# A change to a kernel

A Trainium2 kernel in raw Bass. Each change is traced through the code before it is run; then its result is given, and at the end why.

## The inputs

From the reference program:

~~~python
kernel_name = 'mk_lm_tower_d2_tok_ids512_r4_d45d56'
~~~

The reference program's inputs, by name, type and shape:

~~~text
x: int32 [16, 128]
L0_tok_E: float32 [30522, 128]
L0_tok_Wq: float32 [128, 16]
L0_tok_bq: float32 [16]
L0_tok_Wk: float32 [128, 16]
L0_tok_bk: float32 [16]
L0_tok_Wv: float32 [128, 16]
L0_tok_bv: float32 [16]
L0_tok_Wo: float32 [128, 128]
L0_tok_bo: float32 [128]
L0_tok_ln_g: float32 [128]
L0_tok_ln_b: float32 [128]
L0_tok_W1: float32 [128, 512]
L0_tok_b1: float32 [512]
L0_tok_W2: float32 [512, 128]
L0_tok_b2: float32 [128]
L0_attn_ip_w: float32 [128, 128]
L0_attn_ip_b: float32 [128]
L0_attn_fw_ln_g: float32 [2, 128]
L0_attn_fw_ln_b: float32 [2, 128]
L0_attn_fw_slow_w: float32 [2, 1544, 128]
L0_attn_fw_out_w: float32 [2, 128, 512]
L0_attn_ff_ln_g: float32 [128]
L0_attn_ff_ln_b: float32 [128]
L0_attn_ff_w1: float32 [512, 128]
L0_attn_ff_b1: float32 [512]
L0_attn_ff_w2: float32 [128, 512]
L0_attn_ff_b2: float32 [128]
L0_ffn_ln_in_g: float32 [128]
L0_ffn_ln_in_b: float32 [128]
L0_ffn_router_w: float32 [128, 16]
L0_ffn_router_b: float32 [16]
L0_ffn_ew1: float32 [16, 128, 512]
L0_ffn_eb1: float32 [16, 512]
L0_ffn_ew2: float32 [16, 512, 128]
L0_ffn_eb2: float32 [16, 128]
L0_ffn_sw1: float32 [128, 256]
L0_ffn_sb1: float32 [256]
L0_ffn_sw2: float32 [256, 128]
L0_ffn_sb2: float32 [128]
L0_ffn_ff_ln_g: float32 [128]
L0_ffn_ff_ln_b: float32 [128]
L0_ffn_ff_w1: float32 [128, 512]
L0_ffn_ff_b1: float32 [512]
L0_ffn_ff_w2: float32 [512, 128]
L0_ffn_ff_b2: float32 [128]
L1_attn_in_proj_w: float32 [3, 512, 128]
L1_attn_conv_w: float32 [3, 256, 4]
L1_attn_conv_b: float32 [3, 256]
L1_attn_x_proj_w: float32 [3, 64, 256]
L1_attn_dt_proj_w: float32 [3, 256, 32]
L1_attn_dt_proj_b: float32 [3, 256]
L1_attn_A_log: float32 [3, 256, 16]
L1_attn_D_param: float32 [3, 256]
L1_attn_out_proj_w: float32 [3, 128, 256]
L1_attn_ln_g: float32 [3, 128]
L1_attn_ln_b: float32 [3, 128]
L1_attn_lstm_w_ih: float32 [2, 256, 128]
L1_attn_lstm_w_hh: float32 [2, 256, 64]
L1_attn_lstm_b_ih: float32 [2, 256]
L1_attn_lstm_b_hh: float32 [2, 256]
L1_attn_fusion_w: float32 [128, 256]
L1_attn_fusion_b: float32 [128]
L1_ffn_gate_w: float32 [64, 128]
L1_ffn_w1: float32 [64, 128, 64]
L1_ffn_w3: float32 [64, 128, 64]
L1_ffn_w2: float32 [64, 64, 128]
L1_ffn_sw1: float32 [128, 128]
L1_ffn_sw3: float32 [128, 128]
L1_ffn_sw2: float32 [128, 128]
~~~

## The kernel

This version passes the check below. Parts that the changes do not touch are left out, as marked.

~~~python
import numpy as np
from contextlib import ExitStack
import concourse.bass as bass
from concourse import mybir
from concourse.bass import ds
FP32 = mybir.dt.float32
BF16 = mybir.dt.bfloat16
U32 = mybir.dt.uint32
ALU = mybir.AluOpType
ACT = mybir.ActivationFunctionType
AX = mybir.AxisListType
P = 128
# ... lines 13 to 30 left out
        last = nc.vector.bn_stats(stats[:, j, :], psum[:, j, :])
# ... lines 32 to 35 left out
        last = nc.vector.bn_aggr(moments[:, j, :], stats[:, j, :])
# ... lines 37 to 65 left out
def norm_scale(nc, act, dst, src, gain_bias, s, k):
    for g in range(GROUPS):
        act.wait_ge(s["xT_mm"], GROUPS * k + g + 1)
        if gain_bias is None:
            last = nc.scalar.activation(dst(g), src(g), ACT.Copy)
# ... lines 71 to 73 left out
def token_stage(nc, io, m, weights):
    LAYERS, DH, HEADS = 4, 16, 8
# ... lines 76 to 83 left out
    with ExitStack() as mem:
# ... lines 85 to 106 left out
        A = [m.bank[2 * g] for g in range(GROUPS)]
# ... lines 108 to 118 left out
        with nc.Block() as block:
# ... lines 120 to 343 left out
            def _(pe):
# ... lines 345 to 375 left out
                def attended(it):
# ... lines 377 to 380 left out
                    nc.tensor.matmul(B[g], centre[:, :], hT[:, g, :], start=True, stop=False, skip_group_check=True)
                    pe.wait_ge(s["vn_done"], n)
                    for j in range(GS):
                        last = nc.tensor.matmul(B4[g][:, j, :], v[:, g, j, :], es[:, g, j, :], start=False, stop=(j == GS - 1), skip_group_check=True)
# ... lines 385 to 459 left out
def combine_ffn_stage(nc, io, m, x):
# ... lines 461 to 463 left out
    with ExitStack() as mem:
# ... lines 465 to 479 left out
        def seqs(g):
            return slice(GS * g, GS * (g + 1))
        with nc.Block() as block:
# ... lines 483 to 533 left out
                normed(GROUPS - 1)
                finish(GROUPS - 2)
                finish(GROUPS - 1)
                dve.wait_ge(s["down_done"], GROUPS)
            @block.tensor
            def _(pe):
                pe.wait_ge(s["w_in"], 96)
                for g in range(GROUPS):
                    pe.wait_ge(s["xh_done"], g + 1)
                    if g >= 2:
                        pe.wait_ge(s["xT_done"], g - 1)
                    for j in range(GS):
                        last = nc.tensor.transpose(turn_ps[g % 2][:, j, :], n["xh"][:, g, j, :], m.ident)
                    last.then_inc(s["xT_mm"], 1)
                    pe.wait_ge(s["xT_done"], g + 1)
                    for c in range(FC):
                        if g > 0:
                            pe.wait_ge(s["up_done"], FC * (g - 1) + c + 1)
                        nc.tensor.matmul(up_ps[c], w1[:, c * P:(c + 1) * P], xT[:, g, :], start=True, stop=True).then_inc(s["up_mm"], 1)
                    if g >= 2:
                        pe.wait_ge(s["down_done"], g - 1)
                    for c in range(FC):
                        pe.wait_ge(s["up_done"], FC * g + c + 1)
                        for j in range(GS):
                            if c == 0:
                                nc.tensor.matmul(down_ps[g % 2][:, j, :], m.ones_row[0:1, 0:P], b2[:, :], start=(j == 0), stop=False, skip_group_check=True)
                            last = nc.tensor.matmul(down_ps[g % 2][:, j, :], up[:, g % 2, c, j * P:(j + 1) * P], w2[:, c, :], start=False,
                                                    stop=(c == FC - 1), skip_group_check=True)
                    last.then_inc(s["down_mm"], 1)
    close_semaphores(nc, s)
def delta_rule_stage(nc, io, m, w):
    H, DH = 8, 64
    HH = H // 2
    BLK, NB = 32, 4
    LAG = 11
    SLOTS = 4
    LAYERS = 2
    ITEMS = LAYERS * BATCH
    FC = 4
    GROUP = P // (NB * H)
    s = open_semaphores(nc, "zeroed stats_done mom_done ln_done rstd_done pair_stats pair_mom pair_ln pair_rstd xh_done xT_mm hT_done qk_mm vb_mm mx_done sub_done "
                            "eb_done ebp_done beta_done exp_done sum_done rz_done norm_done turn_mm turned a_mm a_done pt_mm pt_done v_done "
                            "blocks_out blocks_in multiplied subtracted selected inv_done inv_out xt_in0 xt_in1 xt_in2 xt_in3 "
                            "bt_mm bt_done r_mm u_done u_mm o_mm o_done out_mm out_done "
                            "xf_done tf_mm tf_done up_mm up_done down_mm ffn_done")
    xt_in = [s["xt_in%d" % k] for k in range(SLOTS)]
    with ExitStack() as mem:
        def sb(name, shape, dt=FP32):
            return mem.enter_context(nc.sbuf_tensor("fw_" + name, shape, dt))
        causal = w["causal"]
        eps = sb("eps", [P, 1])
        stats, mom = sb("stats", [P, BATCH, 6]), sb("mom", [P, BATCH, 2])
        logv, rstd = sb("logv", [P, BATCH]), sb("rstd", [P, BATCH])
        pair_stats, pair_mom = sb("pair_stats", [P, 2, 6]), sb("pair_mom", [P, ITEMS, 2, 2])
        pair_log, pair_rstd = sb("pair_log", [P, 2]), sb("pair_rstd", [P, ITEMS, 2])
        xf, xfT, up = sb("xf", [P, D]), sb("xfT", [P, P]), sb("up", [P, FC, P])
        xh, hT = sb("xh", [P, D]), sb("hT", [P, P])
        mx, zs, rz = (sb(x, [P, 2, 2 * H]) for x in ("mx", "zs", "rz"))
        eb, beta = sb("eb", [P, H]), sb("beta", [P, 2, H])
        qk = sb("qk", [P, 2, 2 * H, DH])
        qkT = sb("qkT", [P, 2, HH, P])
        A = sb("A", [P, LAG, H, P])
        PT = sb("PT", [P, LAG, H, P])
        vb = sb("vb", [P, LAG, H, DH])
        XT = sb("XT", [P, SLOTS, H, P])
        nBT = sb("nBT", [P, H, (NB - 1) * BLK])
        U = sb("U", [P, H, DH])
        OT = sb("OT", [P, HH, P])
        Z = m.zeros[:, :].rearrange("p (k t c) -> p k t c", k=2, t=BLK)
        Y = sb("Y", [P, BLK, BLK])
        tmp = sb("tmp", [P, 256])
        misc, bv, RU, BT = m.bank[0], m.bank[3], m.bank[7], m.bank[6]
        xT_ps, beta_ps, out_ps = misc[:, 0:P], misc[:, P:P + H], misc[:, 2 * P:3 * P]
        qk_ps = m.psum[:, 1:3, :].rearrange("p n (h e) -> p (n h) e", h=H)
        S = [m.bank[4 + par][:, :].rearrange("p (j c) -> p j c", j=HH) for par in range(2)]
        bv8 = bv[:, :].rearrange("p (h e) -> p h e", h=H)
        RU8 = RU[:, :].rearrange("p (h e) -> p h e", h=H)
        BT4 = BT[:, :].rearrange("p (j c) -> p j c", j=HH)
        O4 = RU[:, :].rearrange("p (j c) -> p j c", j=HH)
        tf_ps, down_ps = m.bank[2][:, 0:P], m.bank[2][:, P:2 * P]
# ... lines 614 to 619 stand in the diff
            return 0 <= e < BATCH
        def again(j):
            return BATCH <= j < ITEMS
        def pairs_until(t):
            return t - LAG if t >= LAG + 1 else 0
        with nc.Block() as block:
            @block.sync
            def _(sp):
                sp.wait_ge(m.slots_zeroed, m.slots_zeroed_count)
                sp.wait_ge(s["zeroed"], 2)
                def extract(j):
                    sp.wait_ge(s["a_done"], j + 1)
                    for i in range(NB):
                        sp.dma_start(blocks[j, i].rearrange("h a b -> a h b"),
                                     A[BLK * i:BLK * (i + 1), j % LAG, :, BLK * i:BLK * (i + 1)]).then_inc(s["blocks_out"], 16)
                def load_problems(g):
                    sp.wait_ge(s["blocks_out"], 16 * NB * GROUP * (g + 1))
                    if g >= 2:
                        sp.wait_ge(s["inv_done"], g - 1)
                    sp.dma_start(Z[:, g % 2].rearrange("p t c -> p (t c)"),
                                 blocks[GROUP * g:GROUP * (g + 1)].rearrange("j i h a b -> (j i h) (a b)")).then_inc(s["blocks_in"], 16)
                def store_inverses(g):
                    sp.wait_ge(s["inv_done"], g + 1)
                    sp.dma_start(inverses[GROUP * g:GROUP * (g + 1)].rearrange("j i h b a -> (j i h) (b a)"),
                                 Y[:, :, :].rearrange("p b a -> p (b a)")).then_inc(s["inv_out"], 16)
                    sp.wait_ge(s["inv_out"], 16 * (g + 1))
                    for j in range(GROUP * g, GROUP * (g + 1)):
                        if j >= SLOTS:
                            sp.wait_ge(s["r_mm"], j - SLOTS + 1)
                            sp.wait_ge(s["bt_mm"], 2 * (j - SLOTS) + 2)
                        for i in range(NB):
                            sp.dma_start(XT[BLK * i:BLK * (i + 1), j % SLOTS, :, BLK * i:BLK * (i + 1)],
                                         inverses[j, i].rearrange("h b a -> b h a")).then_inc(xt_in[j % SLOTS], 16)
                stores_after = {7: 0}
                stores_after.update({GROUP * g + 6: g for g in range(1, ITEMS // GROUP - 1)})
                for j in range(ITEMS):
                    extract(j)
                    if j % GROUP == GROUP - 1:
                        load_problems(j // GROUP)
                    if j in stores_after:
                        store_inverses(stores_after[j])
                store_inverses(ITEMS // GROUP - 1)
            @block.gpsimd
            def _(pool):
                nc.gpsimd.memset(eps[:, :], EPS).then_inc(s["zeroed"], 1)
                nc.gpsimd.memset(XT[:, :, :, :], 0.0).then_inc(s["zeroed"], 1)
                steps = 0
                for g in range(ITEMS // GROUP):
                    pool.wait_ge(s["blocks_in"], 16 * (g + 1))
                    z = Z[:, g % 2]
                    for u in range(1, BLK - 1):
                        rows = BLK - 1 - u
                        part = tmp[:, 0:rows * u].rearrange("p (t c) -> p t c", t=rows)
                        if steps > 0:
                            pool.wait_ge(s["subtracted"], steps)
                        nc.gpsimd.tensor_tensor(part, z[:, u + 1:BLK, u:u + 1].to_broadcast([P, rows, u]),
                                                z[:, u:u + 1, 0:u].to_broadcast([P, rows, u]), ALU.mult).then_inc(s["multiplied"], 1)
                        steps += 1
                        pool.wait_ge(s["multiplied"], steps)
                        nc.gpsimd.tensor_tensor(z[:, u + 1:BLK, 0:u], z[:, u + 1:BLK, 0:u], part, ALU.subtract).then_inc(s["subtracted"], 1)
                    pool.wait_ge(s["subtracted"], steps)
                    if g > 0:
                        pool.wait_ge(s["inv_out"], 16 * g)
                    nc.gpsimd.affine_select(out=Y[:, :, :], in_=z.rearrange("p t c -> p c t"), compare_op=ALU.is_gt, fill=0.0, base=0,
                                            pattern=[[-1, BLK], [1, BLK]], channel_multiplier=0).then_inc(s["selected"], 1)
                    pool.wait_ge(s["selected"], g + 1)
                    nc.gpsimd.memset(Y[:, :, :].rearrange("p b a -> p (b a)")[:, 0:BLK * BLK:BLK + 1], -1.0).then_inc(s["inv_done"], 1)
            @block.scalar
            def _(act):
                nc.scalar.preload_act_table_set("natural_log_exp_and_others")
                act.wait_ge(w["loaded"], w["loads"])
                act.wait_ge(s["zeroed"], 1)
                def roots(k, seqs):
                    act.wait_ge(s["mom_done"], k + 1)
                    nc.scalar.activation(logv[:, seqs], mom[:, seqs, 1], ACT.Ln, bias=eps[:, 0:1]).then_inc(s["ln_done"], 1)
                    act.wait_ge(s["ln_done"], k + 1)
                    nc.scalar.activation(rstd[:, seqs], logv[:, seqs], ACT.Exp, scale=-0.5).then_inc(s["rstd_done"], 1)
                def pair_roots(t, count):
                    act.wait_ge(s["pair_mom"], count)
                    nc.scalar.activation(pair_log[:, :], pair_mom[:, t % ITEMS, :, 1], ACT.Ln, bias=eps[:, 0:1]).then_inc(s["pair_ln"], 1)
                    act.wait_ge(s["pair_ln"], count)
                    nc.scalar.activation(pair_rstd[:, t % ITEMS, :], pair_log[:, :], ACT.Exp, scale=-0.5).then_inc(s["pair_rstd"], 1)
                def hidden(j):
                    act.wait_ge(s["xT_mm"], j + 1)
# ... lines 704 to 710 stand in the diff
                        act.wait_ge(s["u_mm"], 3 * j)
                    for i in range(1, NB):
                        last = nc.scalar.activation(nBT[0:BLK * i, HH * half:HH * (half + 1), BLK * (i - 1):BLK * i],
                                                    BT4[0:BLK * i, :, BLK * i:BLK * (i + 1)], ACT.Copy)
                    last.then_inc(s["bt_done"], 1)
                roots(0, slice(0, GROUP))
                hidden(0)
                roots(1, slice(GROUP, BATCH))
                for t in TURNS:
                    f, b, n, e = t, t - LAG, t - LAG + 1, t - LAG - 1
                    if feeds(e) or again(f + 2):
                        pair_roots(t, pairs_until(t))
                    if front(b):
                        for i in (1, 2):
                            act.wait_ge(s["u_mm"], 3 * b + i)
                            rows_of_u(i)
                    if front(f - 1):
                        act.wait_ge(s["turn_mm"], f)
                        if f > 1:
                            act.wait_ge(s["pt_mm"], f - 1)
                        for k in range(2):
                            last = nc.scalar.activation(qkT[:, k], S[k], ACT.Copy)
                        last.then_inc(s["turned"], 1)
                    if front(b):
                        act.wait_ge(s["u_mm"], 3 * b + 3)
                        rows_of_u(3)
                    if front(f):
                        act.wait_ge(s["vb_mm"], f + 1)
                        if f > 0:
                            act.wait_ge(s["ebp_done"], f)
                        nc.scalar.activation(eb[:, :], beta_ps, ACT.Exp, scale=-1.0).then_inc(s["eb_done"], 1)
                        act.wait_ge(s["sub_done"], f + 1)
                        nc.scalar.activation(qk[:, f % 2], qk[:, f % 2], ACT.Exp).then_inc(s["exp_done"], 1)
                    if feeds(e):
                        act.wait_ge(s["tf_mm"], e + 1)
                        nc.scalar.activation(xfT[:, :], tf_ps, ACT.Identity, bias=w["ffn_gb"][:, 1:2],
                                             scale=w["ffn_gb"][:, 0:1]).then_inc(s["tf_done"], 1)
                    if front(n):
                        links(0, n)
                    if front(b):
                        act.wait_ge(s["o_mm"], b + 1)
                        if b > 0:
                            act.wait_ge(s["out_mm"], b)
                        nc.scalar.activation(OT[:, :, :], O4, ACT.Copy).then_inc(s["o_done"], 1)
                    if front(f + 1):
                        hidden(f + 1)
                    if feeds(e):
                        act.wait_ge(s["up_mm"], e + 1)
                        for c in range(FC):
                            last = nc.scalar.activation(up[:, c, :], up_ps[:, c, :], ACT.Relu, bias=w["b1"][:, c:c + 1])
                        last.then_inc(s["up_done"], 1)
                    if front(n):
                        links(1, n)
                        act.wait_ge(s["r_mm"], n + 1)
                        if n > 0:
                            act.wait_ge(s["o_mm"], n)
                        rows_of_u(0)
            @block.vector
            def _(dve):
                dve.wait_ge(w["loaded"], w["loads"])
                def statistics(k, seqs):
                    for j in seqs:
                        last = nc.vector.bn_stats(stats[:, j, :], m.res[:, j, :])
                    last.then_inc(s["stats_done"], 1)
                    dve.wait_ge(s["stats_done"], k + 1)
                    for j in seqs:
                        last = nc.vector.bn_aggr(mom[:, j, :], stats[:, j, :])
                    last.then_inc(s["mom_done"], 1)
                def pair_statistics(t, count):
                    for k, j in enumerate((t - LAG - 1, t + 2 - BATCH)):
                        if 0 <= j < BATCH:
                            dve.wait_ge((s["out_done"], s["ffn_done"])[k], j + 1)
                            last = nc.vector.bn_stats(pair_stats[:, k, :], m.res[:, j, :])
                    last.then_inc(s["pair_stats"], 1)
                    dve.wait_ge(s["pair_stats"], count)
                    if count >= 3:
                        dve.wait_ge(s["pair_ln"], count - 1)
                    for k, j in enumerate((t - LAG - 1, t + 2 - BATCH)):
                        if 0 <= j < BATCH:
                            last = nc.vector.bn_aggr(pair_mom[:, t % ITEMS, k, :], pair_stats[:, k, :])
# ... lines 791 to 803 left out
                def value(j):
                    dve.wait_ge(s["vb_mm"], j + 1)
                    dve.wait_ge(s["beta_done"], j + 1)
                    if j >= LAG:
                        dve.wait_ge(s["r_mm"], j - LAG + 1)
                    nc.vector.scalar_tensor_tensor(out=vb[:, j % LAG], in0=bv8, scalar=-1.0, in1=beta[:, j % 2, :].unsqueeze(2).to_broadcast([P, H, DH]),
# ... lines 810 to 813 left out
                for t in TURNS:
                    f, b, e = t, t - LAG, t - LAG - 1
# ... lines 816 to 821 left out
                    if front(f):
# ... lines 823 to 828 left out
                        nc.vector.tensor_tensor(qk[:, x], qk_ps, mx[:, x, :].unsqueeze(2).to_broadcast([P, 2 * H, DH]),
# ... lines 830 to 843 left out
                    if front(f - 1):
                        j = f - 1
                        dve.wait_ge(s["a_mm"], j + 1)
                        if j >= LAG:
                            dve.wait_ge(s["bt_mm"], 2 * (j - LAG) + 2)
                            dve.wait_ge(s["blocks_out"], 16 * NB * GROUP * ((j - LAG) // GROUP + 1))
                        dve.wait_ge(s["beta_done"], j + 1)
                        for par in range(2):
                            last = nc.vector.tensor_tensor(A[:, j % LAG, par:H:2, :], S[par],
                                                           beta[:, j % 2, par:H:2].unsqueeze(2).to_broadcast([P, HH, P]), ALU.mult)
                        last.then_inc(s["a_done"], 1)
                    if front(f):
                        dve.wait_ge(s["sum_done"], f + 1)
                        nc.vector.reciprocal(rz[:, x, :], zs[:, x, :]).then_inc(s["rz_done"], 1)
                        dve.wait_ge(s["rz_done"], f + 1)
                        nc.vector.tensor_tensor(qk[:, x], qk[:, x], rz[:, x, :].unsqueeze(2).to_broadcast([P, 2 * H, DH]),
                                                ALU.mult).then_inc(s["norm_done"], 1)
                    if front(f - 1):
                        j = f - 1
                        dve.wait_ge(s["pt_mm"], j + 1)
                        if j >= LAG:
                            dve.wait_ge(s["o_mm"], j - LAG + 1)
                        for par in range(2):
                            last = nc.vector.tensor_tensor(PT[:, j % LAG, par:H:2, :], S[par],
                                                           causal[:, :].unsqueeze(1).to_broadcast([P, HH, P]), ALU.mult)
                        last.then_inc(s["pt_done"], 1)
                    if front(b):
                        dve.wait_ge(s["out_mm"], b + 1)
                        to = m.res if b < BATCH else m.h
                        nc.vector.tensor_tensor(to[:, b % BATCH, :], out_ps, to[:, b % BATCH, :], ALU.add).then_inc(s["out_done"], 1)
                    if feeds(e):
                        dve.wait_ge(s["down_mm"], e + 1)
                        nc.vector.tensor_tensor(m.res[:, e, :], down_ps, m.res[:, e, :], ALU.add).then_inc(s["ffn_done"], 1)
                dve.wait_ge(s["out_done"], ITEMS)
            @block.tensor
            def _(pe):
                pe.wait_ge(w["loaded"], w["loads"])
                def turn_hidden(j):
                    pe.wait_ge(s["xh_done"], j + 1)
                    if j > 0:
                        pe.wait_ge(s["eb_done"], j)
                    nc.tensor.transpose(xT_ps, xh[:, :], m.ident).then_inc(s["xT_mm"], 1)
                def queries_keys(j):
                    pe.wait_ge(s["hT_done"], j + 1)
                    if j > 0:
                        pe.wait_ge(s["sub_done"], j)
                    if feeds(j - LAG - 2):
                        pe.wait_ge(s["ffn_done"], j - LAG - 1)
                    wqkv = w["qkv"][j // BATCH]
                    for k in range(2):
                        last = nc.tensor.matmul(m.bank[1 + k][:, :], hT[:, :], wqkv[:, k, :], start=True, stop=True)
                    last.then_inc(s["qk_mm"], 1)
                def values_beta(j):
                    if j > 0:
                        pe.wait_ge(s["v_done"], j)
                    nc.tensor.matmul(beta_ps, hT[:, :], w["beta"][j // BATCH][:, :], start=True, stop=True)
                    nc.tensor.matmul(bv[:, :], hT[:, :], w["qkv"][j // BATCH][:, 2, :], start=True, stop=True).then_inc(s["vb_mm"], 1)
                def turn_queries_keys(j):
                    pe.wait_ge(s["norm_done"], j + 1)
                    if j > 0:
                        pe.wait_ge(s["pt_done"], j)
                    for k in range(2):
                        for h in range(HH):
                            last = nc.tensor.transpose(S[k][:, h, :], qk[:, j % 2, H * k + 2 * h:H * k + 2 * h + 2, :].rearrange("p h e -> p (h e)"), m.ident)
                    last.then_inc(s["turn_mm"], 1)
                def scores(k, sem):
                    for h in range(H):
                        lo = DH * (h % 2)
                        last = nc.tensor.matmul(S[h % 2][:, h // 2, :], qkT[lo:lo + DH, 1, h // 2, :], qkT[lo:lo + DH, k, h // 2, :], start=True, stop=True)
                    last.then_inc(sem, 1)
                def links(half, j):
                    if 2 * j + half > 0:
                        pe.wait_ge(s["bt_done"], 2 * j + half)
                    if half == 0:
                        pe.wait_ge(xt_in[j % SLOTS], 16 * NB * (j // SLOTS + 1))
                    for h in range(HH * half, HH * (half + 1)):
                        last = nc.tensor.matmul(BT4[:, h % HH, :], A[:, j % LAG, h, :], XT[:, j % SLOTS, h, :], start=True, stop=True)
                    last.then_inc(s["bt_mm"], 1)
                def right_side(j):
                    if j > 0:
                        pe.wait_ge(s["o_done"], j)
# ... lines 925 to 940 stand in the diff
                    for h in range(H):
                        lo = DH * (h % 2)
                        last = nc.tensor.matmul(O4[lo:lo + DH, h // 2, :], U[:, h, :], PT[:, j % LAG, h, :], start=True, stop=True)
                    last.then_inc(s["o_mm"], 1)
                def output(j):
                    pe.wait_ge(s["o_done"], j + 1)
                    if j > 0:
                        pe.wait_ge(s["out_done"], j)
                    if j >= BATCH:
                        nc.tensor.matmul(out_ps, m.ident, m.res[:, j - BATCH, :], start=True, stop=False)
                    for h in range(HH):
                        last = nc.tensor.matmul(out_ps, OT[:, h, :], w["out"][j // BATCH][:, h, :], start=(h == 0 and j < BATCH), stop=(h == HH - 1))
                    last.then_inc(s["out_mm"], 1)
                def feed_turn(j):
                    pe.wait_ge(s["xf_done"], j + 1)
                    pe.wait_ge(s["sub_done"], j + LAG + 2)
                    nc.tensor.transpose(tf_ps, xf[:, :], m.ident).then_inc(s["tf_mm"], 1)
                def feed_up(j):
                    pe.wait_ge(s["tf_done"], j + 1)
                    for c in range(FC):
                        last = nc.tensor.matmul(up_ps[:, c, :], w["w1"][:, c * P:(c + 1) * P], xfT[:, :], start=True, stop=True)
                    last.then_inc(s["up_mm"], 1)
                def feed_down(j):
                    pe.wait_ge(s["up_done"], j + 1)
                    nc.tensor.matmul(down_ps, m.ones_row[0:1, 0:P], w["b2"][:, :], start=True, stop=False)
                    for c in range(FC):
                        last = nc.tensor.matmul(down_ps, up[:, c, :], w["w2"][:, c, :], start=False, stop=(c == FC - 1))
                    last.then_inc(s["down_mm"], 1)
                turn_hidden(0)
                for t in TURNS:
                    f, b, n, e = t, t - LAG, t - LAG + 1, t - LAG - 1
                    if front(b):
                        block_row(1, b)
                    if front(f):
                        queries_keys(f)
                    if front(b):
                        block_row(2, b)
                    if front(f - 1):
                        turn_queries_keys(f - 1)
                    if front(b):
                        block_row(3, b)
                    if front(f):
                        if b > 0:
                            pe.wait_ge(s["out_done"], b)
                        values_beta(f)
                    if feeds(e):
                        feed_turn(e)
                    if front(n):
                        links(0, n)
                    if front(f - 1):
                        pe.wait_ge(s["turned"], f)
                        scores(1, s["a_mm"])
                    if feeds(e):
                        feed_up(e)
                    if front(b):
                        read_out(b)
                    if front(f + 1):
                        turn_hidden(f + 1)
                    if front(n):
                        links(1, n)
                    if front(f - 1):
                        pe.wait_ge(s["a_done"], f)
                        scores(0, s["pt_mm"])
                    if feeds(e):
                        feed_down(e)
                    if front(n):
                        right_side(n)
                    if front(b):
                        if front(f + 1):
                            pe.wait_ge(s["hT_done"], f + 2)
                        output(b)
    close_semaphores(nc, s)
def token_attention_stage(nc, io, m):
    with ExitStack() as mem:
        def sb(name, shape, dt=FP32):
            return mem.enter_context(nc.sbuf_tensor("aw_" + name, shape, dt))
        m.res = sb("res", [P, BATCH, D])
        w = dict(gb=[sb("gb%d" % k, [P, 2]) for k in range(2)], qkv=[sb("qkv%d" % k, [P, 3, 512]) for k in range(2)],
                 beta=[sb("beta%d" % k, [P, 8]) for k in range(2)], out=[sb("out%d" % k, [P, 4, D]) for k in range(2)],
                 causal=sb("causal", [P, P]), ffn_gb=sb("ffn_gb", [P, 2]), w1=sb("w1", [P, 512]), b1=sb("b1", [P, 4]),
# ... lines 1021 to 1035 left out
DIN, NSTATE, NTAPS, DTR = 256, 16, 4, 32
HALVES = DIN // P
GATES, HD = 4, 64
# ... lines 1039 to 1051 left out
def mamba_front_stage(nc, io, m, z, r, layer):
    first = layer == 0
    s = open_semaphores(nc, "which_in w_in made scaled bias_done cleared out_mm stats_done mom_done var_done root_done shift_done xh_done xT_mm xT_done "
                            "in_mm gate_done taps conv_done u_done dbl_mm rows_done hi_done rest_done mid_done split_done rows_out dt_mm x_done abs_done "
                            "e_done w_done ln_done a_exp a_done diff_done masked_done t_done dt_done dtu_done")
    with ExitStack() as mem:
# ... lines 1058 to 1065 left out
        rows = m.zeros[0:2 * DTR, :].rearrange("p (g t) -> p g t", g=GROUPS)
# ... lines 1067 to 1070 left out
        def cols(g):
            return slice(g * GT, (g + 1) * GT)
        def source(g):
            return m.h[:, GS * g:GS * (g + 1), :] if first else rows_ps[g % 2]
        with nc.Block() as block:
            @block.sync
            def _(sp):
# ... lines 1078 to 1082 left out
                for g in range(GROUPS):
                    sp.wait_ge(s["rows_done"], g + 1)
                    sp.dma_start(io["c_rows"][layer][:, cols(g)], rows[DTR + NSTATE:2 * DTR, g, :]).then_inc(s["rows_out"], 16)
# ... lines 1086 to 1104 left out
            def _(act):
# ... lines 1106 to 1113 left out
                def turned(g):
                    act.wait_ge(s["xT_mm"], g + 1)
                    if first:
                        nc.scalar.activation(m.xT[:, g, :], m.bank[g % 2], ACT.Copy).then_inc(s["xT_done"], 1)
# ... lines 1118 to 1123 left out
                def channels(g):
                    act.wait_ge(s["conv_done"], g + 1)
                    nc.scalar.activation(z["u"][:, :, cols(g)], conv[:, g % 2].rearrange("p f j c -> p f (j c)"), ACT.Silu).then_inc(s["u_done"], 1)
                def projected(g):
                    act.wait_ge(s["dbl_mm"], g + 1)
                    nc.scalar.activation(rows[:, g, :], dbl_ps[0:2 * DTR, :], ACT.Copy).then_inc(s["rows_done"], 1)
                    nc.scalar.activation(z["bc"][32:64, g, :], dbl_ps[32:64, :], ACT.Copy).then_inc(s["hi_done"], 1)
# ... lines 1131 to 1181 left out
            def _(dve):
# ... lines 1183 to 1198 left out
                def convolve(g):
                    dve.wait_ge(s["in_mm"], 4 * g + HALVES)
                    if g >= 2:
                        dve.wait_ge(s["u_done"], g - 1)
# ... lines 1203 to 1278 left out
            def _(pe):
                def output(g):
# ... lines 1281 to 1284 left out
                    for j in range(GS):
                        at = slice(g * GT + j * P, g * GT + (j + 1) * P)
# ... lines 1287 to 1309 left out
                def project(g):
                    pe.wait_ge(s["u_done"], g + 1)
# ... lines 1312 to 1316 left out
                def step_in(g, f):
# ... lines 1318 to 1320 left out
                    nc.tensor.matmul(dt_ps, z["dw"][:, f * P:(f + 1) * P], rows[0:DTR, g, :], start=True, stop=True).then_inc(s["dt_mm"], 1)
# ... lines 1322 to 1353 left out
def mamba_scan_stage(nc, io, m, z, r, layer):
# ... lines 1355 to 1363 left out
    with ExitStack() as mem:
# ... lines 1365 to 1386 left out
        def turn(k):
            c = k // NSTATE
            return c, slice(c * GT, (c + 1) * GT), k % NSTATE
        with nc.Block() as block:
# ... lines 1391 to 1421 left out
            def _(act):
# ... lines 1423 to 1428 left out
                def copy_b(k):
# ... lines 1430 to 1432 left out
                    nc.scalar.activation(b_sb[:, k % 2, :], rest_ps, ACT.Copy).then_inc(s["b_copied"], 1)
                def gate_input(i):
# ... lines 1435 to 1437 left out
                    for d in range(2):
                        half = slice(HD * d, HD * (d + 1))
# ... lines 1440 to 1444 left out
                nc.scalar.activation(decay4[:, :, :, 0:1].rearrange("p f b o -> p (f b) o"),
                                     z["dt"][:, 0, 0:HALVES * GS].unsqueeze(2), ACT.Copy, scale=0.0)
                if lstm:
                    nc.scalar.activation(cell_ps, r["cell"][:, :], ACT.Copy).then_inc(s["cell_set"], 1)
# ... lines 1449 to 1466 left out
                if lstm:
                    act.wait_ge(s["hidden_done"], TURNS)
                    nc.scalar.activation(r["cell"][:, :], cell_ps, ACT.Copy).then_inc(s["cell_kept"], 1)
                    act.wait_ge(s["cell_kept"], 1)
            @block.vector
            def _(dve):
# ... lines 1473 to 1476 left out
                def finish(c):
                    dve.wait_ge(s["y_mm"], NSTATE * (c + 1))
                    cols = slice(c * GT, (c + 1) * GT)
# ... lines 1480 to 1506 left out
            def _(pe):
# ... lines 1508 to 1517 left out
                def skip_path(c):
# ... lines 1519 to 1522 left out
                    for f in range(HALVES):
                        last = nc.tensor.matmul(y_ps[:, f, :], diag[:, f, :], z["u"][:, f, c * GT:(c + 1) * GT], start=True, stop=False, skip_group_check=True)
                    last.then_inc(s["du_mm"], 1)
                def accumulate(k, f):
# ... lines 1527 to 1531 left out
                    last = nc.tensor.matmul(y_ps[:, f, :], m.ident, hc[:, k % 2, f, :], start=False, stop=(n == NSTATE - 1), skip_group_check=True)
                    if f == HALVES - 1:
                        last.then_inc(s["y_mm"], 1)
                def lstm_step(k):
# ... lines 1536 to 1539 left out
                    nc.tensor.matmul(step_ps, m.ident, r["pre"][:, first_step + k, :, :].rearrange("p q b -> p (q b)"),
                                     start=True, stop=False, skip_group_check=True)
                    for q in range(GATES):
                        for d in range(2):
                            rows = slice(HD * d, HD * (d + 1))
                            last = nc.tensor.matmul(step_ps[rows, q * BATCH:(q + 1) * BATCH], r["whh"][rows, q, rows], hs[rows, first_step + k, :],
                                                    start=False, stop=(q == GATES - 1), skip_group_check=True)
# ... lines 1547 to 1554 left out
                def lstm_cell(k):
                    pe.wait_ge(s["parts_done"], k + 1)
                    nc.tensor.matmul(cell_ps, half_ident[:, :], parts[:, BATCH:2 * BATCH], start=True, stop=False, skip_group_check=True)
                    nc.tensor.matmul(cell_ps, m.ident, parts[:, 0:BATCH], start=False, stop=True, skip_group_check=True).then_inc(s["cell_mm"], 1)
# ... lines 1559 to 1610 left out
def routing_buffers(sb, tag, experts):
    n = BATCH
    return dict(
        E=experts, scores=sb(tag + "_scores", [P, n, experts]), top=sb(tag + "_top", [P, n, 8]),
        index=sb(tag + "_index", [P, n, 8], U32), indexf=sb(tag + "_indexf", [P, 2, n]),
        chosen=[sb(tag + "_chosen%d" % k, [P, n, experts]) for k in range(2)], both=sb(tag + "_both", [P, n, experts]),
        before=sb(tag + "_before", [P, n + 1, experts]), place=sb(tag + "_place", [P, n, experts]),
# ... lines 1618 to 1622 left out
        last = nc.vector.max(out=r["top"][:, b, :], in_=r["scores"][:, b, :])
# ... lines 1624 to 1626 left out
        last = nc.vector.max_index(r["index"][:, b, :], r["top"][:, b, :], r["scores"][:, b, :])
# ... lines 1628 to 1632 left out
        last = nc.vector.tensor_tensor(r["chosen"][k][:, :, :], r["iota"][:, :].unsqueeze(1).to_broadcast([P, n, E]),
                                       r["indexf"][:, k, :].unsqueeze(2).to_broadcast([P, n, E]), ALU.is_equal)
# ... lines 1635 to 1637 left out
    nc.vector.tensor_tensor(r["both"][:, :, :], r["chosen"][0][:, :, :], r["chosen"][1][:, :, :], ALU.add).then_inc(s["both_done"], 1)
# ... lines 1639 to 1641 left out
        nc.vector.tensor_tensor(r["before"][:, b + 1, :], r["before"][:, b, :], r["both"][:, b, :], ALU.add).then_inc(s["before_done"], 1)
def count_earlier(nc, pe, r, dst, s):
    pe.wait_ge(s["before_done"], BATCH + 1)
    for b in range(BATCH):
        nc.tensor.matmul(dst[:, b, :], r["earlier"][:, :], r["both"][:, b, :], start=True, stop=False, skip_group_check=True)
        last = nc.tensor.matmul(dst[:, b, :], r["ones"][:, :], r["before"][:, b, :], start=False, stop=True, skip_group_check=True)
# ... lines 1648 to 1677 left out
def combine_store_stage(nc, io, m, x):
    s = open_semaphores(nc, "first_done second_done stored")
    with ExitStack() as mem:
        ys = mem.enter_context(nc.sbuf_tensor("c2_y", [P, 2, BATCH, D], FP32))
        with nc.Block() as block:
# ... lines 1683 to 1691 left out
            def _(sp):
                for g in range(GROUPS):
                    sp.wait_ge(s["second_done"], g + 1)
                    seqs = slice(GS * g, GS * (g + 1))
# ... lines 1696 to 1742 left out
def mixture1_route_stage(nc, io, m, x):
    s = open_semaphores(nc, ROUTE_SEMS + "w_in logit_mm max_done shift_done exp_done sum_done rz_done gate_done tiles_mm tiles_done ends_done "
                            "base_done place_done slot_done te_done weights_done comb_done combT_mm combT_done bias_mm bias_done up_mm up_done down_mm down_done")
    with ExitStack() as mem:
# ... lines 1747 to 1760 left out
        tiles, ends, base = sb("r1_tiles", [P, E1]), sb("r1_ends", [P, E1]), sb("r1_base", [P, E1])
# ... lines 1762 to 1774 left out
        with nc.Block() as block:
# ... lines 1776 to 1798 left out
            def _(dve):
# ... lines 1800 to 1832 left out
                nc.vector.tensor_tensor(r["place"][:, :, :], small, over_b(base[:, :]), ALU.add).then_inc(s["place_done"], 1)
                dve.wait_ge(s["place_done"], 1)
                pick(nc, dve, r, r["place"][:, :, :], s, 0)
# ... lines 1836 to 1856 left out
            def _(pe):
                pe.wait_ge(s["w_in"], 176)
                for t in range(BATCH):
                    nc.tensor.matmul(small[:, t, :], m.ones_row[0:1, 0:P], b[:, :], start=True, stop=False, skip_group_check=True)
                    last = nc.tensor.matmul(small[:, t, :], x["hT"][:, t // GS, t % GS * P:(t % GS + 1) * P], w[:, :], start=False, stop=True,
                                            skip_group_check=True)
# ... lines 1863 to 2019 left out
def closing_route_stage(nc, io, m, z, r, x):
    E = E2
# ... lines 2022 to 2026 left out
    with ExitStack() as mem:
# ... lines 2028 to 2031 left out
        iota, earlier, ones = sb("iota", [P, E]), sb("earlier", [P, P]), sb("ones", [P, P])
# ... lines 2033 to 2042 left out
        both, before = sb("both", [P, BATCH, E]), sb("before", [P, BATCH + 1, E])
# ... lines 2044 to 2046 left out
        A = [m.bank[2 * g] for g in range(GROUPS)]
# ... lines 2048 to 2051 left out
        place = [k[:, GS * E:2 * GS * E].rearrange("p (j e) -> p j e", j=GS) for k in A]
        bias_ps = B[GROUPS - 1][:, 0:D]
        by_seq = m.lstmT[:, :].rearrange("p (b t) -> p b t", b=BATCH)
        def seqs(g):
            return slice(GS * g, GS * (g + 1))
        def cols(g):
            return slice(GT * g, GT * (g + 1))
        with nc.Block() as block:
# ... lines 2060 to 2084 left out
            def _(act):
                def lstm_rows(g):
                    nc.scalar.activation(by_seq[0:HD, seqs(g), :], r["hs"][0:HD, 1:P + 1, seqs(g)].rearrange("p t b -> p b t"), ACT.Copy, scale=0.5)
                    nc.scalar.activation(by_seq[HD:P, seqs(g), ::-1], r["hs"][HD:P, 1:P + 1, seqs(g)].rearrange("p t b -> p b t"), ACT.Copy,
# ... lines 2089 to 2107 left out
                def turned(g):
                    act.wait_ge(s["xT_mm"], g + 1)
                    nc.scalar.activation(hT[:, g, :], B[g], ACT.Copy).then_inc(s["hT_done"], 1)
# ... lines 2111 to 2149 left out
            def _(dve):
# ... lines 2151 to 2200 left out
                def pick(g):
                    dve.wait_ge(s["count_mm"], g + 1)
                    for k in range(2):
                        if g > 0:
                            dve.wait_ge(s["picked"], 2 * (g - 1) + k + 1)
                        nc.vector.tensor_tensor(product[:, k], chosen[k][:, seqs(g), :], place[g], ALU.mult).then_inc(s["product_done"], 1)
# ... lines 2207 to 2315 left out
            def _(pe):
# ... lines 2317 to 2342 left out
                def count(g):
                    pe.wait_ge(s["both_done"], g + 1)
                    pe.wait_ge(s["before_done"], GS * (g + 1))
                    nc.tensor.matmul(place[g], earlier[:, :], both[:, seqs(g), :], start=True, stop=False)
                    nc.tensor.matmul(place[g], ones[:, :], before[:, seqs(g), :], start=False, stop=True).then_inc(s["count_mm"], 1)
# ... lines 2348 to 2518 left out
def program(nc, io):
    with ExitStack() as mem:
        m = Model()
        m.psum = mem.enter_context(nc.psum_tensor("psum", [P, 8, 512], FP32))
        m.bank = [m.psum[:, i, :] for i in range(8)]
# ... lines 2524 to 2529 left out
        m.zeros = mem.enter_context(nc.sbuf_tensor("zeros", [P, 16 * D], FP32))
# ... lines 2531 to 2541 left out
def rows(a):
    a = np.asarray(a)
    return a.reshape(-1, P, a.shape[-1]).transpose(1, 0, 2)
def layouts(i):
# ... lines 2546 to 2563 left out
    o["L0_tok_W1"] = rows(i["L0_tok_W1"].T)
    o["L0_tok_W2"] = rows(i["L0_tok_W2"])
# ... lines 2566 to 2573 left out
    o["L0_attn_ff_w2"] = rows(i["L0_attn_ff_w2"].T)
# ... lines 2575 to 2598 left out
    o["L1_attn_fusion_w"] = rows(i["L1_attn_fusion_w"].T)
# ... lines 2600 to 2606 left out
    for n in ("sw2", "ff_w2"):
        o["L0_ffn_" + n] = rows(i["L0_ffn_" + n])
# ... lines 2609 to 2638 left out
~~~

## The check

Each version is built for the chip and then run in the instruction-level simulator with its race detector on. The run must end, and the outputs must be finite and agree with the reference within bounds. A version can fail by a data race, a semaphore race, a deadlock, NaN or inf, wrong values, a read of memory that it has not written, or a refusal by the build. The simulator fills memory that was never written with NaN and refuses most reads of bytes that still belong to an earlier tile.

## Change 1, to the kernel above

~~~diff
--- before.py
+++ after.py
@@ -614,6 +614,9 @@
         up_ps = m.bank[1][:, :].rearrange("p (c t) -> p c t", c=FC)
         blocks, inverses = io["fw_blocks"], io["fw_inverses"]
         TURNS = range(ITEMS + LAG)
+        def place(i, r):
+            g = (i + r) % NB
+            return slice(BLK * g, BLK * (g + 1))
         def front(j):
             return 0 <= j < ITEMS
         def feeds(e):
@@ -704,7 +707,9 @@
                     gb = w["gb"][j // BATCH]
                     nc.scalar.activation(hT[:, :], xT_ps, ACT.Identity, bias=gb[:, 1:2], scale=gb[:, 0:1]).then_inc(s["hT_done"], 1)
                 def rows_of_u(i):
-                    nc.scalar.activation(U[BLK * i:BLK * (i + 1), :, :], RU8[BLK * i:BLK * (i + 1)], ACT.Copy).then_inc(s["u_done"], 1)
+                    for r in range(HH):
+                        last = nc.scalar.activation(U[BLK * i:BLK * (i + 1), 2 * r:2 * r + 2, :], RU8[place(i, r), 2 * r:2 * r + 2, :], ACT.Copy)
+                    last.then_inc(s["u_done"], 1)
                 def links(half, j):
                     act.wait_ge(s["bt_mm"], 2 * j + half + 1)
                     if half == 0 and j > 0:
@@ -925,16 +930,18 @@
                     for h in range(H):
                         for i in range(NB):
                             rows = slice(BLK * i, BLK * (i + 1))
-                            last = nc.tensor.matmul(RU8[rows, h, :], XT[rows, j % SLOTS, h, rows], vb[rows, j % LAG, h, :], start=(h == 0),
+                            last = nc.tensor.matmul(RU8[place(i, h // 2), h, :], XT[:, j % SLOTS, h, rows], vb[:, j % LAG, h, :], start=(h == 0),
                                                     stop=False, skip_group_check=True)
                     last.then_inc(s["r_mm"], 1)
                 def block_row(i, j):
                     pe.wait_ge(s["u_done"], NB * j + i)
                     if i == 1:
                         pe.wait_ge(s["bt_done"], 2 * j + 2)
-                    for h in range(H):
-                        last = nc.tensor.matmul(RU8[BLK * i:BLK * (i + 1), h, :], nBT[0:BLK * i, h, BLK * (i - 1):BLK * i], U[0:BLK * i, h, :],
-                                                start=False, stop=(i == NB - 1 and h == H - 1), skip_group_check=True)
+                    for q in range(2):
+                        for r in range(HH):
+                            h = 2 * r + q
+                            last = nc.tensor.matmul(RU8[place(i, r), h, :], nBT[0:BLK * i, h, BLK * (i - 1):BLK * i], U[0:BLK * i, h, :],
+                                                    start=False, stop=(i == NB - 1 and h == H - 1), skip_group_check=True)
                     last.then_inc(s["u_mm"], 1)
                 def read_out(j):
                     pe.wait_ge(s["u_done"], NB * j + NB)
~~~

### Trace

1. The diff, in order.
 - `place(i, r)` is new: a 32-partition slice at quadrant (i + r) % 4.
 - `rows_of_u(i)` makes four ScalarE copies, one per head pair r, from bank 7 (`RU8[place(i, r), 2r:2r+2]`) to `U` rows 32i. One `u_done` increment remains.
 - `right_side` writes `RU8[place(i, h // 2), h]` and contracts over all 128 partitions of `XT` and `vb`.
 - `block_row` writes `RU8[place(i, r), h]` with h = 2r + q, heads in the order 0,2,4,6,1,3,5,7. Its `u_mm` increment stays on the last matmul.

2. Names and shapes. `place` stands beside `front`, so the scalar and tensor closures both see it. BLK = 32, NB = 4, HH = 4. place(0, 0..3) starts at 0, 32, 64, 96; place(3, 0..3) at 96, 0, 32, 64. No slice wraps. Head h has r = h // 2, and in `block_row` (2r + q) // 2 = r, so both writers choose the same quadrant. A copy source is [32, 2, 64] and its destination `U[32i:32i+32, 2r:2r+2, :]` is [32, 2, 64]. The shapes match, and r = 0..3 covers heads 0 to 7 once.

3. Does each block keep its own PSUM place? For a fixed head, i = 0..3 maps one to one onto the quadrants. Head 5 (r = 2) has i = 0,1,2,3 at quadrants 2,3,0,1, in columns 320 to 383. Different heads have different columns. Thus `right_side` makes 32 disjoint writes that fill the bank, and no row block lands on another.

4. Can `start=(h == 0)` clear bits that are needed? The Trainium skill's PSUM page gives the zero region as the whole bank times the quadrants written, with bits kept per quadrant and column. At h = 0, r is 0, so i = 0..3 clears quadrants 0,1,2,3 once each, before any h = 1 matmul. Head 0's own bits are then set. At h = 2 the quadrants are 1,2,3,0, all cleared already, with columns 128 to 191 unwritten: overwrite. The last one, h = 7, i = 3, goes to quadrant (3 + 3) % 4 = 2, columns 448 to 511: bit clear, overwrite. Later `block_row` finds every bit set and adds. `O4` left data and bits in this bank, but the h = 0 starts clear the bits of all four quadrants. The flags still work under the rotation.

5. The widened contraction. Could partitions outside `rows` add garbage? `XT[:, slot, h, rows]` has nonzero data only in partitions `rows`: the DMA writes only `XT[BLK * i:BLK * (i + 1), ..., BLK * i:BLK * (i + 1)]`, and the pool fills all of `XT` with 0.0. The sync queue has `wait_ge(s["zeroed"], 2)` before any DMA, and `links(0, j)` waits `xt_in` >= 64 * (j // 4 + 1) before `right_side(j)` on the same queue. For j = 0 that is 64; for j = 4, slot 0, it is 128. So zeros and inverses are both ordered before the read. Zero times vb is zero if vb is finite. The old four-row-block loop already read every partition of the same `vb` slot.

6. Slot reuse under the wider reads. The store into slot j % 4 waits `r_mm` >= j − 3 and `bt_mm` >= 2(j − 4) + 2. For j = 4: r_mm >= 1, bt_mm >= 2. `r_mm` is on the last of 32 matmuls, and the TensorE page says matmuls complete in program order, so all wide reads are over. `value(j)` waits `r_mm` >= j − LAG + 1 before rewriting vb slot j % 11; at j = 11 that is 1, which covers the wide read of item 0. As for the first write of vb, `values_beta(j + 1)` waits `v_done` >= j + 1 on the tensor queue, well before `right_side(j)`; for the final items, the earlier `values_beta` calls cover all but j = ITEMS − 1. The printed lines show no direct wait for that last one, but `scores(0)` for it waits `a_done`, and `a_done` comes later on VectorE; the exact place of the `value` call is in omitted lines. The diff changes no order there.

7. Recursion values. `block_row(i)` contracts `U[0:32i]` with `nBT[0:32i, h, 32(i-1):32i]`, unchanged, and adds into place(i, r). The copy for i reads place(i, r) and restores natural rows in `U`. For i = 2, head 6 (r = 3): right side, link sum and copy all use quadrant 1, landing in `U` rows 64 to 95. `read_out` takes U and PT in natural order, which matches.

8. Bank 7 between ScalarE and TensorE: a copy now reads all four quadrants. Could a matmul write one meanwhile? Counts for item 0: `r_mm` 1, copies of i = 0, `u_done` 1; `block_row(1, 0)` waits 1, gives `u_mm` 1; copies of i = 1, `u_done` 2; `block_row(2, 0)` waits 2; `block_row(3, 0)` waits 3, giving `u_mm` 3; copies, `u_done` 4; `read_out` waits 4. For item 5: waits 21, 22, 23, 24. The `u_done` increment sits on the fourth copy, and the PSUM page calls ScalarE's queue strict FIFO, so the first three precede it. `right_side(j)` waits `o_done` >= j, so the `O4` reader is finished. Every bank 7 write is fenced from both sides.

9. Reuse of `U`. rows_of_u(0) for item n waits `o_mm` >= n, after the last read of the old U; rows 1 to 3 follow it on the same queue. `block_row` waits on `u_done` before reading the rows below i. There is no overlap.

10. TensorE tiling. `right_side` has K = 128, M = 32 at column tiles 0 to 96; `block_row` has K = 32, 64, 96 starting at partition 0. All share row position 0, so the hazard of different row tiles in one bank does not arise. Different column tiles touch different partitions of the bank, which the PSUM page allows. Starts are multiples of 32.

11. Operand legality of the shifted copy: ScalarE input at quadrant (i + r) % 4, output at quadrant i, 32 partitions each, fp32. The SBUF page says each operand carries its own start address with a common channel count, so the differing starts can be encoded.

12. Forecast weighing. Semaphore totals are the same: one `u_done` per call, one `u_mm` per row, one `r_mm` per item. The riskiest new access is the four-quadrant ScalarE read of bank 7, closed by `pe.wait_ge(s["u_done"], NB * j + i)` and the `u_mm` waits. The remaining doubt is over the quadrant-shifting copy. A pass is expected.

Verdict before the run: it passes the check (chance of passing: 90 in 100).

### Result

The version passed the check. It also gave the right result on a Trainium2 chip.

## Why change 1 passed

A near version failed with a data race:

~~~text
PsumBankConflict: PSUM bank conflict (core 0): PE WRITE(psum) and the earlier PE WRITE(psum) both use PSUM bank 7, partitions 32-63, and nothing orders them: the earlier instruction is PE instruction #653 and engine PE is only synchronized with PE instructions through #634. PSUM collision: two Tensor Engine matmuls from different row tiles (stationary operands at SBUF partitions 32 and 0, tiling mode 32x32) write the same PSUM bank quadrant (partitions 32-63 and 32-63) without ordering. The PE array runs different row tiles of one tiling mode concurrently; on trn2 this is NRT error 1004 (PSUM_COLLISION) at 4 or more fp32 columns per matmul and silently wrong sums at 1-2 columns.
[cut]
~~~

From that version to this one:

~~~diff
--- before.py
+++ after.py
@@ -931,5 +931,5 @@
                         for i in range(NB):
                             rows = slice(BLK * i, BLK * (i + 1))
-                            last = nc.tensor.matmul(RU8[place(i, h // 2), h, :], XT[rows, j % SLOTS, h, rows], vb[rows, j % LAG, h, :], start=(h == 0),
+                            last = nc.tensor.matmul(RU8[place(i, h // 2), h, :], XT[:, j % SLOTS, h, rows], vb[:, j % LAG, h, :], start=(h == 0),
                                                     stop=False, skip_group_check=True)
                     last.then_inc(s["r_mm"], 1)
~~~

`right_side` could most easily have broken. The rule, from the message and the PSUM page: two TensorE writes from different row tiles of one tiling mode must not enter one bank quadrant unordered. A matmul's row tile follows the start partition of its stationary operand.

The near version kept `XT[rows, ...]` and `vb[rows, ...]` but wrote to `RU8[place(i, h // 2), h, :]`. At h = 0 and 1, i = 1 writes partitions 32-63 of bank 7 from row tile 32. At h = 2, i = 0 writes the same quadrant from row tile 0. That fits the message: stationary operands at SBUF partitions 32 and 0, mode 32x32, partitions 32-63. These heads are the likely pair, since the message does not name them.

In the kernel before the change, output and operands in `right_side` both used `rows`, so within it quadrant i was only fed by row tile i.

The passing line takes `XT[:, j % SLOTS, h, rows]` and `vb[:, j % LAG, h, :]`. Every matmul of `right_side` then spans all 128 rows from partition 0, so no second row tile exists there. The sum is unchanged because `XT` is zeroed by the pool and the DMAs fill only its diagonal blocks. `block_row` also starts at partition 0 and waits on `u_done` before writing.

The trace in hindsight. The forecast was right. Step 10 decided it: "All share row position 0, so the hazard of different row tiles in one bank does not arise." Step 5 supplied the other half, that the widened contraction adds only zeros times `vb`.

Step 6 rested in part on left-out lines, for the place of the last `value` call, and said so; the diff does not alter that order.

The result settles the open doubt of steps 11 and 12: the copy from one quadrant to another builds, and the chip gave the right result with it. It also bears out the finiteness of `vb` that step 5 assumed.

To carry over. When a change moves the output quadrant of small-K TensorE matmuls within one PSUM bank, list for each quadrant the start partitions of the stationary operands that write it; unordered writes from two row tiles of one mode collide. If the contraction is widened to avoid that, check that the added stationary rows are written zeros and the added moving rows are finite.
